# A change to a kernel

A Trainium2 kernel in raw Bass. Each change is traced through the code before it is run; then its result is given, and at the end why.

## The inputs

From the reference program:

~~~python
kernel_name = 'mk_metaformer_d1_conv_nhwc768_r2_e43b19'
~~~

The reference program's inputs, by name, type and shape:

~~~text
x: float32 [4, 32, 32, 384]
L0_conv_in_proj_w: float32 [384, 384]
L0_conv_conv_w: float32 [192, 1, 3, 3]
L0_conv_conv_b: float32 [192]
L0_conv_x_proj_w: float32 [4, 56, 192]
L0_conv_dt_projs_w: float32 [4, 192, 24]
L0_conv_dt_projs_b: float32 [4, 192]
L0_conv_A_logs: float32 [768, 16]
L0_conv_Ds: float32 [768]
L0_conv_out_norm_g: float32 [192]
L0_conv_out_norm_b: float32 [192]
L0_conv_out_proj_w: float32 [384, 192]
L0_ffn_Wg: float32 [8, 384]
L0_ffn_bg: float32 [8]
L0_ffn_W1: float32 [8, 469, 384]
L0_ffn_W2: float32 [8, 469, 384]
L0_ffn_W3: float32 [8, 384, 469]
~~~

## The kernel

This version passes the check below. Parts that the changes do not touch are left out, as marked.

~~~python
from contextlib import ExitStack
import concourse.bass as bass
from concourse import mybir
F32 = mybir.dt.float32
BF16 = mybir.dt.bfloat16
I32 = mybir.dt.int32
U32 = mybir.dt.uint32
ALU = mybir.AluOpType
ACT = mybir.ActivationFunctionType
AX_X = mybir.AxisListType.X
P = 128
NB, HH, WW, DM = 4, 32, 32, 384
L = HH * WW
DI, NS, R, ND = 192, 16, 24, 4
PAIRS = NB // 2
CG = 3
KC = DM // P
TT = L // P
HALF = 512
NE, F = 8, 469
FC = 4
TOK = NB * L
TILES = TOK // P
NT = TILES + NE
PW = WW + 2
# ... lines 26 to 32 stand in the diff
MEAN, RSTD = DM, DM + 1
MAX_LOG = 80.5
F_LAST = F - (FC - 1) * P
def build(nc, x, w_in, conv_w, conv_b, w_xd, w_dt, bias_row, a_log, d_skip, ln_g, ln_b, w_out,
          w_gate, b_gate, w1, w2, w3, sel, ident_d, half_ones, tri_d, out):
    ctx = ExitStack()
    with ctx:
# ... lines 40 to 43 left out
        def sems(*ns):
            return [sem(n) for n in ns]
        z_dram = nc.dram_tensor("z_dram", [P, CG * L], F32, kind="Internal").ap()
        bc_dram = nc.dram_tensor("bc_dram", [ND, 4 * NS, L], F32, kind="Internal").ap()
        step_dram = nc.dram_tensor("step_dram", [ND, 2, P, CG * L], F32, kind="Internal").ap()
        t_dram = nc.dram_tensor("t_dram", [TOK, ROW], F32, kind="Internal").ap()
        ident = sb("ident", [P, P])
# ... lines 51 to 66 left out
        ARENA = 51640
        arena = sb("arena", [P, ARENA])
        top = [0]
        def carve(n):
            at = top[0]
            top[0] += n
            assert top[0] <= ARENA, top[0]
            return arena[:, at:at + n]
        GL = CG * L
        g3 = lambda ap: ap.rearrange("p (j l) -> p j l", j=CG)
        xin = [carve(GL).rearrange("p (t c) -> p t c", t=TT) for _ in range(2)]
        ring_at = top[0]
        X3 = [carve(CG * HALF).rearrange("p (j l) -> p j l", j=CG) for _ in range(IN_ARENA)]
        xd = [carve(L) for _ in range(2)]
        bc_at = top[0]
        Bs = [carve(HALF) for _ in range(B_RING)]
        Cs = [carve(HALF) for _ in range(C_RING)]
# ... lines 84 to 88 left out
        steps = [[carve(CG * HALF).rearrange("p (j l) -> p j l", j=CG) for _ in range(2)] for _ in range(2)]
        top[0] = post_at + 2 * TT * ROW + L
# ... lines 91 to 94 left out
        A = carve(ND * CG * NS).rearrange("p (k j n) -> p k j n", k=ND, j=CG)
        wout = carve(2 * DM).rearrange("p (c m) -> p c m", c=2)
        cw = carve(CG * 9).rearrange("p (j t) -> p j t", j=CG)
        cb = carve(CG)
        brow = carve(1)
        dsk = carve(ND * CG).rearrange("p (k j) -> p k j", k=ND)
# ... lines 101 to 106 stand in the diff
        delta3, du3 = ([g3(t) for t in ts_] for ts_ in (delta, du))
        xc3, y3 = g3(xc), g3(y)
        yT3 = delta3[0]
        xnT = [arena[:, ring_at + b * GL:ring_at + (b + 1) * GL].rearrange("p (k l) -> p k l", k=KC)
               for b in range(2)]
        pad_at = ring_at + 2 * GL
        padf = arena[:, pad_at:pad_at + CG * PW * PW]
# ... lines 114 to 116 left out
        tap = [arena[:, taps_at + i * L:taps_at + (i + 1) * L] for i in range(2)]
        win = du[0][:, 0:KC * DM].rearrange("p (k m) -> p k m", k=KC)
        zs = arena[:, taps_at + 2 * L:taps_at + 2 * L + GL]
        zs3 = g3(zs)
# ... lines 121 to 126 stand in the diff
        wdt = y[:, CG * ND * P:2 * CG * ND * P].rearrange("p (k j m) -> p k j m", k=ND, j=CG)
        top[0] = post_at
        trow = carve(2 * TT * ROW).rearrange("p (t c) -> p t c", t=2 * TT)
        row_of = trow.rearrange("p (t b) c -> p t b c", b=2)
# ... lines 131 to 136 left out
        tn = [arena[:, xc_at + i * DM:xc_at + (i + 1) * DM] for i in range(4)]
        tnT = [arena[:, xc_at + (4 + i) * DM:xc_at + (5 + i) * DM].rearrange("p (k m) -> p k m", k=KC)
# ... lines 139 to 174 left out
        xsT = [carve(KC * P).rearrange("p (k m) -> p k m", k=KC) for _ in range(2)]
        act1 = [carve(F) for _ in range(2)]
        hid = [carve(F) for _ in range(2)]
        hidT = [carve(FC * P).rearrange("p (k m) -> p k m", k=FC) for _ in range(2)]
        yo = [carve(DM) for _ in range(2)]
# ... lines 180 to 182 left out
        psum = ctx.enter_context(nc.psum_tensor("psum", [P, 8, HALF], F32))
        bank = [psum[:, i, :] for i in range(8)]
        Yps, dups, dA = psum[:, 0:CG, :], psum[:, CG:2 * CG, :], [bank[6], bank[7]]
        V3 = [psum[:, 2 + 2 * j:4 + 2 * j, :].rearrange("p h n -> p (h n)") for j in range(CG)]
        s_const, s_setup, s_vset, s_alog = sems("const_loaded", "setup_done", "dve_setup", "a_log_clamped")
        s_x = sems("x_loaded_0", "x_loaded_1")
        s_var, s_std, s_xn, s_xTps, s_xT, s_win, s_proj, s_xh, s_z, s_zst, s_pad, s_conv, s_xc, s_xcr = sems(
# ... lines 190 to 192 left out
        (s_wprep, s_xdps, s_xd, s_vps, s_abs, s_e, s_ln, s_u, s_vread, s_relu, s_delta,
         s_delta_v, s_du) = sems(
# ... lines 195 to 198 left out
        s_b = [sem(f"b_loaded_{u}") for u in range(B_RING)]
        s_c = [sem(f"c_loaded_{u}") for u in range(C_RING)]
        s_dst = sems("delta_stored_0", "delta_stored_1")
        s_dust = sems("du_stored_0", "du_stored_1")
        s_steps = sems("step_loaded_0", "step_loaded_1")
# ... lines 204 to 209 stand in the diff
        s_xr = sems("x_again_0", "x_again_1")
        s_ops, s_t, s_tv, s_ts, s_cols, s_tn, s_tTps, s_tT, s_gps, s_gate, s_tst = sems(
            "out_in_psum", "t_ready", "t_var_ready", "t_std_ready", "row_columns", "tn_ready",
            "tnT_in_psum", "tnT_ready", "gate_in_psum", "gate_ready", "t_stored")
        s_prod, s_taps, s_vch, s_ach, s_iota = sems(
            "tap_product", "taps_summed", "dve_chain", "act_chain", "iotas_ready")
        s_wl, s_hot, s_cum, s_slot, s_tile, s_num, s_sorted, s_first = sems(
# ... lines 217 to 219 left out
        s_yst = sems("y_tile_stored_0", "y_tile_stored_1")
        s_gap, s_xnn, s_eTps, s_eT, s_h, s_sil, s_hid, s_hTps, s_hT, s_yps, s_yo = sems(
# ... lines 222 to 224 left out
        BY_POOL = CG - 1
        ORDER = (0, BY_POOL, 1)
        GROUPS = 2 * TT // 4
        STEPS = ND * 2 * NS
# ... lines 229 to 237 stand in the diff
        @block.sync
        def _(sp):
# ... lines 240 to 246 stand in the diff
            sp.dma_start(win, w_in).then_inc(s_win, 16)
            for dst, src in ((mean_w[:, :], half_ones), (tri[:, :], tri_d), (A, a_log),
                             (cw, conv_w), (cb, conv_b), (brow, bias_row), (dsk, d_skip), (lng, ln_g),
                             (lnb, ln_b), (wout, w_out), (wg[:, :, :], w_gate),
                             (bg[:, :], b_gate.partition_broadcast(P))):
                sp.dma_start(dst, src).then_inc(s_const, 16)
            for p in range(PAIRS):
# ... lines 254 to 270 left out
                def load_steps(g):
                    kk, _, half, _, _ = place(g * NS)
                    count = 16 * (2 * p + kk // 2 + 1)
                    sp.wait_ge(s_dst[kk % 2], count)
                    sp.wait_ge(s_dust[kk % 2], count)
                    for q in range(2):
                        src = g3(step_dram[kk, q])[:, :, half * HALF:(half + 1) * HALF]
                        sp.dma_start(steps[g % 2][q], src).then_inc(s_steps[g % 2], 16)
                def load_rows(s, to, row, loaded):
                    kk, _, half, n, _ = place(s)
                    for b in range(2):
# ... lines 282 to 292 stand in the diff
                        sp.wait_ge(s_hc, c - C_RING + 1)
                    load_rows(s, Cs[c % C_RING], 2 * NS, s_c[c % C_RING])
                for i in range(ND):
                    sp.wait_ge(s_xd, 2 * (ND * p + i + 1))
                    sp.dma_start(bc_dram[PREP[i]], xd[i % 2][64:128, :]).then_inc(s_bcst[i], 16)
                    if i:
                        store_steps(i - 1)
                    if i == 2:
                        load_steps(0)
# ... lines 302 to 309 stand in the diff
                for s in range(STEPS):
                    kk, g, _, n, first = place(s)
                    if n == 0 and first and kk + 1 < ND:
                        sp.wait_ge(s_bcst[kk + 1], 16 * (p + 1))
# ... lines 314 to 329 stand in the diff
                x_again(0)
                x_again(1)
                if p + 1 == PAIRS:
                    sp.wait_ge(s_var2, 2 * PAIRS)
                    for k in range(KC):
                        sp.dma_start(W1[:, k, :], w1[k]).then_inc(s_wl, 16)
                for g in range(GROUPS):
                    sp.wait_ge(s_cols, GROUPS * p + g + 1)
                    for b in range(2):
                        at = (2 * p + b) * L + 2 * g * P
                        sp.dma_start(t_dram[at:at + 2 * P, :].rearrange("(t q) c -> q t c", q=P),
                                     row_of[:, 2 * g:2 * g + 2, b, :]).then_inc(s_tst, 16)
                    if p + 1 == PAIRS and g < KC:
                        sp.dma_start(W2[:, g, :], w2[g]).then_inc(s_wl, 16)
            sp.wait_ge(s_ops, 16 * PAIRS)
# ... lines 345 to 348 left out
        def _(g):
# ... lines 350 to 354 left out
            for p in range(PAIRS):
                if p:
                    g.wait_ge(s_xfree, STEPS * p)
                    g.memset(padf, 0.0).then_inc(s_pad, 1)
                for t in range(1, 9):
# ... lines 360 to 362 left out
                    g.tensor_tensor(acc3[:, BY_POOL, :], acc3[:, BY_POOL, :], tap[t % 2], ALU.add).then_inc(s_taps, 1)
                for i, kk in enumerate(PREP):
                    if i >= 2:
                        g.wait_ge(s_dust[i % 2], 16 * (2 * p + 1))
                    for j in range(CG):
                        n, d = CG * (ND * p + i) + j + 1, delta3[i % 2][:, j, :]
                        if i < ND - 1:
                            done = CG * ((ND - 1) * p + i) + j + 1
                            g.wait_ge(s_relu, n)
                            g.wait_ge(s_ln, n)
                            g.tensor_tensor(d, d, g3(ln_e)[:, j, :], ALU.add).then_inc(s_delta, 1)
                            g.wait_ge(s_delta, done)
                        else:
                            g.wait_ge(s_delta_v, CG * p + j + 1)
                        g.tensor_tensor(du3[i % 2][:, j, :], d, (xc3 if kk < 2 else xcT3)[:, j, :], ALU.mult)\
                         .then_inc(s_du, 1)
                def input_of(s):
# ... lines 380 to 397 stand in the diff
                        g.wait_ge(s_state, states_before(c + 1))
                    x = X3[c % RING]
                    g.tensor_tensor(x, x, Cs[c % C_RING][:, None, :].to_broadcast([P, CG, HALF]), ALU.mult)\
                     .then_inc(s_hc, 1)
                g.wait_ge(s_zld, 16 * (p + 1))
                for h in range(2):
                    cs = slice(h * HALF, (h + 1) * HALF)
                    g.wait_ge(s_yg, 2 * CG * p + CG * h + 1)
                    for b in range(2):
                        src = slice(64 * b, 64 * b + 64)
                        ins = g.tensor_tensor(yz3[0:64, b, cs], y3[src, 0, cs], g3(z2)[src, 0, cs], ALU.mult)
                    ins.then_inc(s_yzp, 1)
            g.wait_ge(s_ops, 16 * PAIRS)
# ... lines 411 to 414 left out
            g.iota(block_no, [[2 * TT, PAIRS], [1, TT], [TT, 2]], base=0, channel_multiplier=0, **small_ok)\
# ... lines 416 to 418 left out
            g.tensor_tensor(number_of[:, :, 0, :], in_tile, block_no[:, :, None].to_broadcast([P, TILES, NT]),
                            ALU.mult).then_inc(s_num, 1)
            g.wait_ge(s_tst, 16 * 2 * GROUPS * PAIRS)
            g.wait_ge(s_first, 1)
            def load_rows(k, rows):
                g.indirect_dma_start(xs[k], None, t_dram, bass.IndirectOffsetOnAxis(rows, 0)).then_inc(s_xs[k], 16)
            for k in range(4):
                load_rows(k, first_rows[:, k:k + 1])
            def store_rows(n, k, more):
                g.wait_ge(s_gap, n + 1)
                g.wait_ge(s_yo, n + 1)
                g.tensor_tensor(gap[:, k:k + 1], one[:, :], one[:, :], ALU.mult).then_inc(s_gap, 1)
# ... lines 431 to 442 left out
        def _(a):
            count = [0]
            def own(ins):
                count[0] += 1
                ins.then_inc(s_ach, 1)
                a.wait_ge(s_ach, count[0])
            def norm_std(p, b):
                cols = slice(b * TT, (b + 1) * TT)
                a.wait_ge(s_var, 2 * p + b + 1)
                a.activation(rstd_in[:, cols], rstd_in[:, cols], ACT.Sqrt).then_inc(s_std, 1)
            for p in range(PAIRS):
# ... lines 454 to 463 left out
                def xh_out(q):
                    j, h = ORDER[q // 2], q % 2
                    a.wait_ge(s_proj, p * 12 + q + 1)
                    a.activation(pad[:, j, 1 + 16 * h:17 + 16 * h, 1:1 + WW],
                                 bank[2 + q].rearrange("p (h w) -> p h w", w=WW), ACT.Copy).then_inc(s_xh, 1)
                def z_out(q):
                    a.wait_ge(s_proj, p * 12 + 6 + q + 1)
                    j, h = q // 2, q % 2
                    a.activation(zs3[:, j, h * HALF:(h + 1) * HALF], bank[2 + q], ACT.Silu).then_inc(s_z, 1)
                def product(t):
                    src = pad[:, BY_POOL, t // 3:t // 3 + HH, t % 3:t % 3 + WW]
                    if t == 0:
                        a.wait_ge(s_xh, p * 6 + 4)
                        a.activation(acc3[:, BY_POOL, :].rearrange("p (h w) -> p h w", w=WW), src, ACT.Identity,
                                     bias=cb[:, BY_POOL:BY_POOL + 1], scale=cw[:, BY_POOL, 0:1]).then_inc(s_prod, 1)
# ... lines 479 to 481 left out
                    a.activation(tap[t % 2].rearrange("p (h w) -> p h w", w=WW), src, ACT.Copy,
                                 scale=cw[:, BY_POOL, t:t + 1]).then_inc(s_prod, 1)
# ... lines 484 to 512 left out
                if p == 0:
                    a.wait_ge(s_alog, 1)
                    own(a.activation(A, A, ACT.Exp))
                    own(a.mul(A, A, -1.0))
                def xd_out(i):
                    c = ND * p + i
                    if i >= 2:
                        a.wait_ge(s_vps, CG * (c - 1))
                        a.wait_ge(s_bcst[i - 2], 16 * (p + 1))
                    for h in range(2):
# ... lines 523 to 528 stand in the diff
                for i in range(ND):
                    c, par = ND * p + i, i % 2
                    E3 = g3(E[par])
                    if i >= 2:
                        a.wait_ge(s_relu, CG * (c - 1))
                    for j in range(CG):
# ... lines 535 to 545 stand in the diff
                        a.wait_ge(s_e, n)
                        if i:
                            a.wait_ge(s_relu, n - CG)
# ... lines 549 to 562 stand in the diff
                                 scale=A[:, KORDER[kk], j, n:n + 1]).then_inc(s_dA, 1)
                def keep_state(s):
                    kk, _, _, n, _ = place(s)
                    c = STEPS * p + s
                    at = 0 if KORDER[kk] >= 2 else HALF - 1
                    a.wait_ge(s_scan, CG * (c + 1))
                    a.activation(state[:, n, :], X3[c % RING][:, :, at], ACT.Copy).then_inc(s_state, 1)
                def y_out(g):
                    kk, _, half, _, _ = place(g * NS)
                    cs, rows = slice(half * HALF, (half + 1) * HALF), slice(16 * half, 16 * half + 16)
                    a.wait_ge(s_xfree, STEPS * p + (g + 1) * NS)
                    if kk % 2 == 0:
                        a.activation((yT3 if kk else y3)[:, :, cs], Yps, ACT.Copy).then_inc(s_yev, 1)
                        return
                    for j in range(CG):
                        to = (y3 if kk == 3 else yT3)[:, j, :].rearrange("p (v u) -> p u v", v=WW)[:, rows, :]
                        ins = a.activation(to, Yps[:, j, :].rearrange("p (u v) -> p u v", v=WW), ACT.Copy)
# ... lines 580 to 598 stand in the diff
                    a.wait_ge(s_yc, 2 * p + h + 1)
                    a.activation(sq3[:, :, cs], y3[:, :, cs], ACT.Square).then_inc(s_sq, 1)
                for h in range(2):
# ... lines 602 to 616 stand in the diff
                            n = 16 * p + q
                            a.wait_ge(s_tTps, n + 1)
                            if q >= 2:
                                a.wait_ge(s_gps, n - 1)
                            a.activation(tnT[q % 2], bank[q % 2][:, 0:KC * P].rearrange("p (k m) -> p k m", k=KC),
                                         ACT.Copy).then_inc(s_tT, 1)
# ... lines 623 to 625 left out
            def xsT_out(n, u):
                a.wait_ge(s_eTps, n + 1)
                a.activation(xsT[u], bank[0][:, 0:KC * P].rearrange("p (k m) -> p k m", k=KC), ACT.Copy)\
# ... lines 629 to 643 left out
        def _(v):
            count = [0]
            def own(ins):
                count[0] += 1
                ins.then_inc(s_vch, 1)
                v.wait_ge(s_vch, count[0])
            v.memset(eps5[:, :], 1e-5)
            v.memset(one[:, :], 1.0).then_inc(s_vset, 1)
            def norm_stats(p, b):
                rows = range(b * TT, (b + 1) * TT)
                v.wait_ge(s_x[b], 16 * (p + 1))
                for q in rows:
                    ins = v.bn_stats(small_in[:, q, :], xin[b][:, q - b * TT, :])
                own(ins)
                for q in rows:
                    ins = v.bn_aggr(mv_in[:, q, :], small_in[:, q, :])
                own(ins)
                v.tensor_scalar(rstd_in[:, b * TT:(b + 1) * TT], mv_in[:, b * TT:(b + 1) * TT, 1], 1e-6, None,
                                ALU.add).then_inc(s_var, 1)
            def norm_rows(p, b):
                cols = slice(b * TT, (b + 1) * TT)
                v.wait_ge(s_std, 2 * p + b + 1)
                own(v.reciprocal(rstd_in[:, cols], rstd_in[:, cols]))
                for t in range(TT):
                    q = b * TT + t
                    v.tensor_scalar(xin[b][:, t, :], xin[b][:, t, :], mv_in[:, q, 0:1], rstd_in[:, q:q + 1],
                                    ALU.subtract, ALU.mult).then_inc(s_xn, 1)
            for p in range(PAIRS):
# ... lines 672 to 675 left out
                if p == 0:
                    v.wait_ge(s_const, 16 * N_CONST)
                    v.tensor_scalar(A, A, MAX_LOG, None, ALU.min).then_inc(s_alog, 1)
# ... lines 679 to 696 left out
                for i in range(ND):
# ... lines 698 to 705 left out
                    for j in range(CG):
                        v.wait_ge(s_u, CG * c + j + 1)
                        u3, e3 = g3(one_e)[:, j, :], g3(E[par])[:, j, :]
                        own(v.scalar_tensor_tensor(u3, u3, -1.0, e3, ALU.add, ALU.subtract))
                        d = delta3[par][:, j, :]
                        v.tensor_tensor(d, d, u3, ALU.subtract).then_inc(s_relu, 1)
                        if i == ND - 1:
                            v.wait_ge(s_relu, CG * c + j + 1)
                            v.wait_ge(s_ln, CG * c + j + 1)
                            v.tensor_tensor(d, d, g3(ln_e)[:, j, :], ALU.add).then_inc(s_delta_v, 1)
                v.wait_ge(s_ln, CG * ND * (p + 1))
                v.wait_ge(s_delta_v, CG * (p + 1))
                v.wait_ge(s_delta, CG * (ND - 1) * (p + 1))
                v.wait_ge(s_relu, CG * ND * (p + 1))
                v.wait_ge(s_du, CG * ND * (p + 1))
                def input_of(s):
# ... lines 722 to 753 stand in the diff
                    v.tensor_tensor(y3[:, :, cs], y3[:, :, cs],
                                    bank[h][:, None, :].to_broadcast([P, CG, HALF]), ALU.subtract)\
                     .then_inc(s_yc, 1)
                def scale(h):
                    cs = slice(h * HALF, (h + 1) * HALF)
                    v.wait_ge(s_std2, 2 * p + h + 1)
                    own(v.reciprocal(std[:, cs], std[:, cs]))
                    v.wait_ge(s_sq, 2 * p + h + 1)
                    v.tensor_tensor(y3[:, :, cs], y3[:, :, cs], std[:, None, cs].to_broadcast([P, CG, HALF]),
                                    ALU.mult).then_inc(s_yn, 1)
                def times_z(h):
                    cs = slice(h * HALF, (h + 1) * HALF)
                    v.wait_ge(s_yg, 2 * CG * p + CG * h + 2)
                    for b in range(2):
                        src = slice(64 * b, 64 * b + 64)
                        v.tensor_tensor(yz3[64:128, b, cs], y3[src, 1, cs], g3(z2)[src, 1, cs], ALU.mult)
                    v.wait_ge(s_yg, 2 * CG * p + CG * h + 3)
                    v.tensor_tensor(yz3[:, 2, cs], y3[:, 2, cs], g3(z2)[:, 2, cs], ALU.mult).then_inc(s_yz, 1)
                scale(0)
                scale(1)
# ... lines 774 to 779 stand in the diff
                v.wait_ge(s_yzp, 2 * (p + 1))
                for g in range(GROUPS):
                    rows, cols = range(4 * g, 4 * g + 4), slice(4 * g, 4 * g + 4)
                    for q in rows:
                        v.wait_ge(s_ops, 16 * p + q + 1)
                        v.tensor_tensor(trow[:, q, 0:DM], bank[4 + q % 4][:, 0:DM], trow[:, q, 0:DM], ALU.add)\
# ... lines 786 to 793 left out
                    v.tensor_scalar(rstd[:, cols], mv[:, cols, 1], 1e-5, None, ALU.add).then_inc(s_tv, 1)
                    v.wait_ge(s_ts, GROUPS * p + g + 1)
                    own(v.reciprocal(rstd[:, cols], rstd[:, cols]))
                    for q in rows:
                        if q >= 4:
                            v.wait_ge(s_tTps, 16 * p + q - 3)
                        v.tensor_scalar(tn[q % 4], trow[:, q, 0:DM], mv[:, q, 0:1], rstd[:, q:q + 1],
                                        ALU.subtract, ALU.mult).then_inc(s_tn, 1)
                    v.tensor_copy(trow[:, cols, MEAN], mv[:, cols, 0])
                    v.tensor_copy(trow[:, cols, RSTD], rstd[:, cols]).then_inc(s_cols, 1)
                    if p + 1 < PAIRS:
# ... lines 805 to 807 left out
                v.tensor_tensor(gate[:, p * 2 * TT:(p + 1) * 2 * TT, :],
                                bank[2][:, 0:2 * TT * NE].rearrange("p (t e) -> p t e", e=NE),
                                bg[:, None, :].to_broadcast([P, 2 * TT, NE]), ALU.add).then_inc(s_gate, 1)
            v.wait_ge(s_gate, PAIRS)
# ... lines 812 to 818 left out
            v.tensor_tensor(hot, bc(rev), best[:, :, None].to_broadcast(E3), ALU.is_equal).then_inc(s_hot, 1)
# ... lines 820 to 841 left out
            v.tensor_tensor(in_tile, iota_n[:, None, :].to_broadcast([P, TILES, NT]),
                            tile_f[:, :, None].to_broadcast([P, TILES, NT]), ALU.is_equal).then_inc(s_tile, 1)
            v.tensor_tensor(in_place, iota_m[:, None, :].to_broadcast([P, TILES, P]),
                            place_f[:, :, None].to_broadcast([P, TILES, P]), ALU.is_equal).then_inc(s_num, 1)
            v.wait_ge(s_tile, 1)
            v.tensor_scalar(number_of[:, :, 1, :], in_tile, lane[:, :], None, ALU.mult).then_inc(s_num, 1)
# ... lines 848 to 856 left out
            v.tensor_scalar(first_rows[:, :], number1[:, 0:4], -1.0, 0.0, ALU.add, ALU.max).then_inc(s_first, 1)
# ... lines 858 to 861 left out
            def norm(n, k, f):
# ... lines 863 to 865 left out
                v.tensor_scalar(xn[k % 2], xs[k][:, 0:DM], xs[k][:, MEAN:MEAN + 1], xs[k][:, RSTD:RSTD + 1],
                                ALU.subtract, ALU.mult).then_inc(s_xnn, 1)
            def gated(n, k):
# ... lines 869 to 871 left out
                v.tensor_tensor(hid[u], act1[u], bank[3 + u][:, 0:F], ALU.mult).then_inc(s_hid, 1)
# ... lines 873 to 879 left out
            def y_out(n, k, stored):
# ... lines 881 to 884 left out
                at = slice(n, n + 1) if isinstance(n, int) else bass.ds(n, 1)
                v.tensor_scalar(move[:, k:k + 1, :], moves[:, at, :], 0.0, None, ALU.add)
                v.tensor_tensor(yo[u], bank[6 + u][:, 0:DM], xs[k][:, 0:DM], ALU.add).then_inc(s_yo, 1)
# ... lines 888 to 908 left out
        def _(pe):
# ... lines 910 to 912 left out
            for p in range(PAIRS):
                if p:
                    pe.wait_ge(s_tT, 16 * p)
                for b in range(2):
                    for k in range(KC):
                        for h in range(2):
                            q = (b * KC + k) * 2 + h
                            pe.wait_ge(s_xn, p * 16 + b * TT + 4 * h + 4)
                            if q >= 2:
                                pe.wait_ge(s_xT, p * 12 + q - 1)
                            for t in range(4):
                                ins = pe.transpose(bank[q % 2][:, t * P:(t + 1) * P],
                                                   xin[b][:, h * 4 + t, k * P:(k + 1) * P], ident[:, :])
                            ins.then_inc(s_xTps, 1)
                pe.wait_ge(s_xT, p * 12 + 12)
                pe.wait_ge(s_win, p * 16 + 16)
                if p:
                    pe.wait_ge(s_gate, p)
                for g in range(12):
# ... lines 932 to 936 left out
                    for k in range(KC):
                        for b in range(2):
                            ins = pe.matmul(bank[2 + g % 6][64 * b:64 * b + 64, :],
                                            win[:, k, j * 64:(j + 1) * 64],
                                            xnT[b][:, k, h * HALF:(h + 1) * HALF], start=(k == 0), stop=(k == KC - 1))
                    ins.then_inc(s_proj, 1)
                pe.wait_ge(s_wprep, 32 * (p + 1))
                def xd_rows(i):
                    kk, c = PREP[i], ND * p + i
# ... lines 946 to 951 stand in the diff
                                pe.wait_ge(s_xcr if kk < 2 else s_xc, CG * p + w + 1)
# ... lines 953 to 963 stand in the diff
                        if i:
                            pe.wait_ge(s_vread, CG * (c - 1) + j + 1)
                        for h in range(2):
                            ins = pe.matmul(bank[2 + 2 * j + h], wdt[0:64, KORDER[PREP[i]], j, :],
# ... lines 968 to 974 stand in the diff
                    if p or g:
                        pe.wait_ge(s_yev, GROUPS_OF_PAIR * p + g)
                    for j in range(CG):
                        lhs, src = (skipw[:, j, :], xc3) if kk == 0 else (ident[:, :], y3 if kk == 1 else yT3)
                        pe.matmul(bank[j], lhs, src[:, j, cs], start=True, stop=False, skip_group_check=True)
# ... lines 980 to 985 stand in the diff
                        ins = pe.matmul(bank[j], ident[:, :], X3[c % RING][:, j, :],
                                        start=False, stop=(n == NS - 1), skip_group_check=True)
                    ins.then_inc(s_xfree, 1)
# ... lines 989 to 996 stand in the diff
                        ins = pe.matmul(bank[h], mean_w[:, :], y3[:, j, h * HALF:(h + 1) * HALF],
                                        start=(j == 0), stop=(j == CG - 1))
                    ins.then_inc(s_mean, 1)
                for h in range(2):
                    pe.wait_ge(s_sq, 2 * p + h + 1)
                    for j in range(CG):
                        ins = pe.matmul(bank[2 + h], mean_w[:, :], sq3[:, j, h * HALF:(h + 1) * HALF],
                                        start=(j == 0), stop=(j == CG - 1))
                    ins.then_inc(s_var2, 1)
                def project(q):
# ... lines 1007 to 1009 left out
                    tokens = slice(q // 2 * P, (q // 2 + 1) * P)
# ... lines 1011 to 1013 left out
                    for b in range(2):
                        half = slice(64 * b, 64 * b + 64)
                        pe.matmul(bank[4 + (q + b) % 4][:, 0:DM], yz3[half, 2, tokens], wout[half, 1, :],
                                  start=False, stop=True).then_inc(s_ops, 1)
                def rows_to_channels(q):
# ... lines 1019 to 1021 left out
                    for k in range(KC):
                        ins = pe.transpose(bank[q % 2][:, k * P:(k + 1) * P], tn[q % 4][:, k * P:(k + 1) * P],
                                           ident[:, :])
# ... lines 1025 to 1056 left out
            def fetch_expert(n, u):
                at = expert_i[0:1, n:n + 1] if isinstance(n, int) else expert_i[0:1, bass.ds(n, 1)]
# ... lines 1059 to 1117 left out
def kernel(**inputs):
# ... lines 1119 to 1128 left out
    w_in = np.ascontiguousarray(a["conv_in_proj_w"].T.reshape(KC, P, 2 * DI).transpose(1, 0, 2))
# ... lines 1130 to 1157 left out
    arrays = dict(
        x=np.ascontiguousarray(a["x"].reshape(NB, L, DM)),
        w_in=w_in,
# ... lines 1161 to 1185 left out
~~~

## The check

Each version is built for the chip and then run in the instruction-level simulator with its race detector on. The run must end, and the outputs must be finite and agree with the reference within bounds. A version can fail by a data race, a semaphore race, a deadlock, NaN or inf, wrong values, a read of memory that it has not written, or a refusal by the build. The simulator fills memory that was never written with NaN and refuses most reads of bytes that still belong to an earlier tile. The race detector takes semaphore waits and drains, with what follows from them, as order. Queue order serves between TensorE's matmuls and transposes, except in the row-tile case below; on another engine it does not order a compute instruction's write after an earlier compute instruction's read, whatever the distance. It also counts as data races, when nothing orders them, two engines on one PSUM bank and 32-partition quadrant, reads included; two matmuls from different row tiles of one tiling mode into one bank and quadrant; and two Pool instructions in which different Q7 cores both read or both write the same 16 partitions, the cores being counted from each operand's start partition. A wait on an engine's compute instruction covers its earlier compute instructions. Most reads of SBUF or PSUM bytes last written under another tensor's name are refused, padding included.

## Change 1, to the kernel above

~~~diff
--- before.py
+++ after.py
@@ -26,7 +26,14 @@
 IN_ARENA = 5
 RING, B_RING, C_RING = 7, 4, 6
 GROUPS_OF_PAIR = 4 * 2
-BY_GPSIMD = (1, 4, 7, 10, 13)
+MAKER = "PDADPDADPDADPDAA"
+BY_SCALAR = (2, 6, 10, 14, 15)
+LAST_D = 13
+SCALED = {15: ((2, 0, 3),), 0: ((2, 3, 8),), 3: ((6, 0, 3),), 4: ((6, 3, 8),), 6: ((10, 0, 5),),
+          8: ((10, 5, 8), (14, 0, 2)), 10: ((14, 2, 7),), 11: ((14, 7, 8),), 12: ((15, 0, 5),), 13: ((15, 5, 8),)}
+LAG = 3
+B_AHEAD = 5
+LB = HALF // P
 KORDER = (0, 2, 1, 3)
 PREP = (0, 1, 2, 3)
 ROW = DM + 2
@@ -101,6 +108,7 @@
         lng = carve(CG)
         lnb = carve(CG)
         skipw = carve(CG * P).rearrange("p (j m) -> p j m", j=CG)
+        BT = carve(ND * TT * 2 * len(BY_SCALAR)).rearrange("p (k t b n) -> p k t b n", k=ND, t=TT, b=2)
         state = carve(NS * CG).rearrange("p (n j) -> p n j", n=NS)
         X3 += [xcT[:, i * CG * HALF:(i + 1) * CG * HALF].rearrange("p (j l) -> p j l", j=CG)
                for i in range(RING - IN_ARENA)]
@@ -121,6 +129,10 @@
         assert taps_at + 2 * L + GL <= bc_at + (B_RING + C_RING) * HALF
         xcT3 = g3(xcT)
         E = [arena[:, b * GL:(b + 1) * GL] for b in range(2)]
+        duT = arena[:, 0:CG * HALF]
+        scaled = [arena[:, (1 + u) * CG * HALF:(2 + u) * CG * HALF] for u in range(2)]
+        blocks = lambda ap: ap.rearrange("p (j t b c) -> p j t b c", j=CG, t=LB, b=2)
+        dAs = [arena[:, 3 * CG * HALF + j * HALF:3 * CG * HALF + (j + 1) * HALF] for j in range(CG)]
         one_e = arena[:, ring_at:ring_at + GL]
         ln_e = arena[:, ring_at + GL:ring_at + 2 * GL]
         wxd = y[:, 0:CG * ND * P].rearrange("p (k j m) -> p k j m", k=ND, j=CG)
@@ -204,6 +216,9 @@
         s_dups, s_dA, s_dbv, s_dbp, s_scan, s_state, s_hc, s_xfree, s_yev, s_skipw = sems(
             "du_in_psum", "dA_ready", "input_of_dve", "input_of_pool", "scan_done", "state_kept", "hc_ready",
             "x_slot_free", "y_taken", "skip_weights")
+        s_btps, s_bt, s_duTps, s_duT, s_scaled, s_dAs, s_inT = sems(
+            "b_columns_in_psum", "b_columns_ready", "duT_in_psum", "duT_ready", "scaled_ready",
+            "dA_in_sbuf", "input_in_psum")
         s_mean, s_yc, s_sq, s_var2, s_std2, s_yn, s_yg, s_zld, s_yz, s_yzp = sems(
             "mean_in_psum", "yc_ready", "sq_ready", "var_in_psum",
             "std2_ready", "yn_ready", "yg_ready", "z_loaded", "yz_ready", "yz_of_pool_ready")
@@ -229,9 +244,10 @@
         def place(s):
             kk, first = s // (2 * NS), (s // NS) % 2 == 0
             return kk, s // NS, int(first == (KORDER[kk] >= 2)), s % NS, first
-        def inputs_before(c, by_pool):
-            of_pool = c // NS * len(BY_GPSIMD) + sum(n < c % NS for n in BY_GPSIMD)
-            return of_pool if by_pool else c - of_pool
+        def inputs_before(c, maker):
+            return c // NS * MAKER.count(maker) + MAKER[:c % NS].count(maker)
+        def rows_before(c):
+            return c - inputs_before(c, "A")
         def states_before(c):
             return c // (2 * NS) * NS + min(c % (2 * NS), NS)
         block = ctx.enter_context(nc.Block())
@@ -240,7 +256,6 @@
             def load_x(p):
                 for b in range(2):
                     sp.dma_start(xin[b], x[2 * p + b].rearrange("(t q) c -> q t c", q=P)).then_inc(s_x[b], 16)
-                sp.dma_start(win, w_in).then_inc(s_win, 16)
             sp.dma_start(xin[0], x[0].rearrange("(t q) c -> q t c", q=P)).then_inc(s_x[0], 16)
             sp.dma_start(ident[:, :], ident_d).then_inc(s_const, 16)
             sp.dma_start(xin[1], x[1].rearrange("(t q) c -> q t c", q=P)).then_inc(s_x[1], 16)
@@ -282,11 +297,13 @@
                         src = bc_dram[kk, row + NS * b + n, half * HALF:(half + 1) * HALF]
                         sp.dma_start(to[64 * b:64 * b + 64, :], src.partition_broadcast(64)).then_inc(loaded, 16)
                 def load_b(s):
-                    c = STEPS * p + s
-                    if s >= B_RING:
-                        by_pool = (s - B_RING) % NS in BY_GPSIMD
-                        sp.wait_ge(s_dbp if by_pool else s_dbv, inputs_before(c - B_RING + 1, by_pool))
-                    load_rows(s, Bs[c % B_RING], 0, s_b[c % B_RING])
+                    r = rows_before(STEPS * p + s)
+                    before = [q for q in range(s) if MAKER[q % NS] != "A"]
+                    if len(before) >= B_RING:
+                        q = before[-B_RING]
+                        maker = MAKER[q % NS]
+                        sp.wait_ge(s_dbp if maker == "P" else s_dbv, inputs_before(STEPS * p + q + 1, maker))
+                    load_rows(s, Bs[r % B_RING], 0, s_b[r % B_RING])
                 def load_c(s):
                     c = STEPS * p + s
                     if s >= C_RING:
@@ -302,8 +319,9 @@
                         load_steps(1)
                         sp.wait_ge(s_bcst[0], 16 * (p + 1))
                         sp.wait_ge(s_zst, 16 * (p + 1))
-                        for s in range(B_RING):
-                            load_b(s)
+                        for s in range(B_AHEAD):
+                            if MAKER[s] != "A":
+                                load_b(s)
                         for s in range(C_RING):
                             load_c(s)
                 store_steps(ND - 1)
@@ -314,16 +332,18 @@
                     if n == 2 and 0 < g < GROUPS_OF_PAIR - 1:
                         sp.wait_ge(s_scan, CG * (STEPS * p + g * NS))
                         load_steps(g + 1)
-                    if s + B_RING < STEPS:
-                        load_b(s + B_RING)
+                    if s + B_AHEAD < STEPS and MAKER[(s + B_AHEAD) % NS] != "A":
+                        load_b(s + B_AHEAD)
                     if s + C_RING < STEPS:
                         load_c(s + C_RING)
                     if s == 2 * NS:
                         sp.wait_ge(s_xfree, STEPS * p + NS + 1)
                         sp.dma_start(z2, z_dram).then_inc(s_zld, 16)
                     if s == 4 * NS and p + 1 < PAIRS:
-                        load_x(p + 1)
+                        sp.dma_start(win, w_in).then_inc(s_win, 16)
                 sp.wait_ge(s_scan, CG * STEPS * (p + 1))
+                if p + 1 < PAIRS:
+                    load_x(p + 1)
                 def x_again(b):
                     sp.dma_start(row_of[:, :, b, 0:DM],
                                  x[2 * p + b].rearrange("(t q) c -> q t c", q=P)).then_inc(s_xr[b], 16)
@@ -380,18 +400,19 @@
                     _, gr, _, n, _ = place(s)
                     c = STEPS * p + s
                     g.wait_ge(s_steps[gr % 2], 32 * (GROUPS_OF_PAIR // 2 * p + gr // 2 + 1))
-                    g.wait_ge(s_b[c % B_RING], 32 * (c // B_RING + 1))
+                    r = rows_before(c)
+                    g.wait_ge(s_b[r % B_RING], 32 * (r // B_RING + 1))
                     if c >= RING:
                         g.wait_ge(s_xfree, c - RING + 1)
-                    g.tensor_tensor(X3[c % RING], steps[gr % 2][1], Bs[c % B_RING][:, None, :].to_broadcast([P, CG, HALF]),
+                    g.tensor_tensor(X3[c % RING], steps[gr % 2][1], Bs[r % B_RING][:, None, :].to_broadcast([P, CG, HALF]),
                                     ALU.mult).then_inc(s_dbp, 1)
                 for s in range(STEPS):
                     kk, _, _, n, first = place(s)
                     c = STEPS * p + s
-                    if s + 2 < STEPS and (s + 2) % NS in BY_GPSIMD:
+                    if s == 0:
+                        input_of(0)
+                    if s + 2 < STEPS and MAKER[(s + 2) % NS] == "P":
                         input_of(s + 2)
-                    if s == 0 and 1 in BY_GPSIMD:
-                        input_of(1)
                     g.wait_ge(s_c[c % C_RING], 32 * (c // C_RING + 1))
                     g.wait_ge(s_scan, CG * (c + 1))
                     if first:
@@ -523,6 +544,11 @@
                         cs = slice(h * HALF, (h + 1) * HALF)
                         a.wait_ge(s_xdps, 2 * c + h + 1)
                         a.activation(xd[i % 2][:, cs], bank[h], ACT.Identity, bias=brow).then_inc(s_xd, 1)
+                def b_columns(i):
+                    c, cols = ND * p + i, bank[0].rearrange("p (t b n) -> p t b n", t=TT, b=4)[:, :, 0:2, :]
+                    a.wait_ge(s_btps, c + 1)
+                    a.activation(BT[:, PREP[i], :, :, 0:4], cols[:, :, :, 2:15:4], ACT.Copy)
+                    a.activation(BT[:, PREP[i], :, :, 4], cols[:, :, :, 15], ACT.Copy).then_inc(s_bt, 1)
                 if p:
                     a.wait_ge(s_tst, 16 * 2 * GROUPS)
                 xd_out(0)
@@ -535,11 +561,13 @@
                         a.wait_ge(s_vps, CG * c + j + 1)
                         a.activation(E3[:, j, :], V3[j], ACT.Abs).then_inc(s_abs, 1)
                     if 0 < i < ND - 1:
+                        b_columns(i)
                         xd_out(i + 1)
                     for j in range(CG):
                         a.wait_ge(s_abs, CG * c + j + 1)
                         a.activation(E3[:, j, :], E3[:, j, :], ACT.Exp, scale=-1.0).then_inc(s_e, 1)
                     if i == 0:
+                        b_columns(0)
                         xd_out(1)
                     for j in range(CG):
                         n = CG * c + j + 1
@@ -549,14 +577,39 @@
                             a.wait_ge(s_delta, CG * ((ND - 1) * p + i - 1) + j + 1)
                         a.activation(g3(one_e)[:, j, :], E3[:, j, :], ACT.Identity, bias=one[:, :]).then_inc(s_u, 1)
                         a.activation(g3(ln_e)[:, j, :], E3[:, j, :], ACT.Ln, bias=one[:, :]).then_inc(s_ln, 1)
+                b_columns(ND - 1)
+                def duT_out(g):
+                    a.wait_ge(s_duTps, GROUPS_OF_PAIR * p + g + 1)
+                    a.wait_ge(s_scaled, 2 * LB * inputs_before(STEPS * p + g * NS, "A"))
+                    a.activation(duT.rearrange("p (j l) -> p j l", j=CG), dups, ACT.Copy).then_inc(s_duT, 1)
+                def scale_duT(s, first, last):
+                    kk, g, half, n, _ = place(s)
+                    c = STEPS * p + s
+                    index = inputs_before(c, "A")
+                    a.wait_ge(s_duT, GROUPS_OF_PAIR * p + g + 1)
+                    a.wait_ge(s_bt, ND * (p + 1))
+                    if index >= 2:
+                        a.wait_ge(s_inT, CG * (index - 1))
+                    for t in range(first, last):
+                        k, b = t // 2, t % 2
+                        a.activation(blocks(scaled[index % 2])[:, :, k, b, :], blocks(duT)[:, :, k, b, :], ACT.Copy,
+                                     scale=BT[:, kk, LB * half + k, b, BY_SCALAR.index(n):BY_SCALAR.index(n) + 1])\
+                         .then_inc(s_scaled, 1)
                 def du_to_psum(g):
                     a.wait_ge(s_steps[g % 2], 32 * (GROUPS_OF_PAIR // 2 * p + g // 2 + 1))
-                    if p or g:
-                        a.wait_ge(s_dbv, inputs_before(STEPS * p + g * NS, False))
+                    a.wait_ge(s_duT, GROUPS_OF_PAIR * p + g + 1)
                     a.activation(dups, steps[g % 2][1], ACT.Copy).then_inc(s_dups, 1)
                 def exp(s, j):
                     kk, g, _, n, _ = place(s)
-                    e = CG * (STEPS * p + s) + j
+                    c = STEPS * p + s
+                    e = CG * c + j
+                    if MAKER[n] == "A":
+                        if inputs_before(c, "A"):
+                            last = c - 1 if MAKER[n - 1] == "A" else c - 4
+                            a.wait_ge(s_scan, CG * last + j + 1)
+                        a.activation(dAs[j], steps[g % 2][0][:, j, :], ACT.Exp,
+                                     scale=A[:, KORDER[kk], j, n:n + 1]).then_inc(s_dAs, 1)
+                        return
                     if e >= 2:
                         a.wait_ge(s_scan, e - 1)
                     a.activation(dA[e % 2], steps[g % 2][0][:, j, :], ACT.Exp,
@@ -580,19 +633,28 @@
                     ins.then_inc(s_yev, 1)
                 a.wait_ge(s_vread, CG * ND * (p + 1))
                 a.wait_ge(s_dst[0], 16 * (2 * p + 2))
+                a.wait_ge(s_relu, CG * ND * (p + 1))
                 for s in range(STEPS):
                     kk, g, _, n, first = place(s)
-                    if s == 0:
-                        du_to_psum(0)
+                    todo = [(g * NS + m if m > n else (g + 1) * NS + m, f, l) for m, f, l in SCALED.get(n, ())]
                     if n == NS - 1 and g + 1 < GROUPS_OF_PAIR:
                         du_to_psum(g + 1)
                     exp(s, 0)
                     exp(s, 1)
+                    if s == 0:
+                        duT_out(0)
+                        du_to_psum(0)
+                        scale_duT(BY_SCALAR[0], 0, 3)
                     if s and place(s - 1)[4]:
                         keep_state(s - 1)
                     exp(s, 2)
                     if n == 2 and g:
                         y_out(g - 1)
+                    for m, f, l in todo:
+                        if m < STEPS:
+                            scale_duT(m, f, l)
+                    if n == NS - 2 and g + 1 < GROUPS_OF_PAIR:
+                        duT_out(g + 1)
                 y_out(GROUPS_OF_PAIR - 1)
                 for h in range(2):
                     cs = slice(h * HALF, (h + 1) * HALF)
@@ -602,15 +664,15 @@
                     a.wait_ge(s_var2, 2 * p + h + 1)
                     a.activation(std[:, h * HALF:(h + 1) * HALF], bank[2 + h], ACT.Sqrt, bias=eps5[:, :])\
                      .then_inc(s_std2, 1)
+                for h in range(2):
+                    cs = slice(h * HALF, (h + 1) * HALF)
+                    a.wait_ge(s_yn, 2 * p + h + 1)
+                    for j in range(CG):
+                        a.activation(y3[:, j, cs], y3[:, j, cs], ACT.Identity, bias=lnb[:, j:j + 1],
+                                     scale=lng[:, j:j + 1]).then_inc(s_yg, 1)
                 if p + 1 < PAIRS:
                     for b in range(2):
                         norm_std(p + 1, b)
-                for h in range(2):
-                    cs = slice(h * HALF, (h + 1) * HALF)
-                    a.wait_ge(s_yn, 2 * p + h + 1)
-                    for j in range(CG):
-                        a.activation(y3[:, j, cs], y3[:, j, cs], ACT.Identity, bias=lnb[:, j:j + 1],
-                                     scale=lng[:, j:j + 1]).then_inc(s_yg, 1)
                 for g in range(GROUPS + 1):
                     if g:
                         for q in range(4 * g - 4, 4 * g):
@@ -722,32 +784,39 @@
                     _, g, _, _, _ = place(s)
                     c = STEPS * p + s
                     v.wait_ge(s_dups, GROUPS_OF_PAIR * p + g + 1)
-                    v.wait_ge(s_b[c % B_RING], 32 * (c // B_RING + 1))
+                    r = rows_before(c)
+                    v.wait_ge(s_b[r % B_RING], 32 * (r // B_RING + 1))
                     if c >= RING:
                         v.wait_ge(s_xfree, c - RING + 1)
-                    v.tensor_tensor(X3[c % RING], dups, Bs[c % B_RING][:, None, :].to_broadcast([P, CG, HALF]),
+                    v.tensor_tensor(X3[c % RING], dups, Bs[r % B_RING][:, None, :].to_broadcast([P, CG, HALF]),
                                     ALU.mult).then_inc(s_dbv, 1)
                 def scans(s):
                     kk, _, _, n, first = place(s)
                     c, way = STEPS * p + s, -1 if KORDER[kk] >= 2 else 1
-                    by_pool = n in BY_GPSIMD
-                    v.wait_ge(s_dbp if by_pool else s_dbv, inputs_before(c + 1, by_pool))
+                    maker = MAKER[n]
+                    if maker == "A":
+                        if c >= RING:
+                            v.wait_ge(s_xfree, c - RING + 1)
+                    else:
+                        v.wait_ge(s_dbp if maker == "P" else s_dbv, inputs_before(c + 1, maker))
                     if not first:
                         v.wait_ge(s_state, states_before(c - NS + 1))
                     for j in range(CG):
-                        x = X3[c % RING][:, j, ::way]
-                        v.wait_ge(s_dA, CG * c + j + 1)
-                        v.tensor_tensor_scan(x, dA[(CG * c + j) % 2][:, ::way], x,
-                                             0.0 if first else state[:, n, j:j + 1], ALU.mult, ALU.add)\
-                         .then_inc(s_scan, 1)
-                input_of(0)
+                        x, ring = X3[c % RING][:, j, ::way], dA[(CG * c + j) % 2][:, ::way]
+                        if maker == "A":
+                            count = CG * inputs_before(c, "A") + j + 1
+                            v.wait_ge(s_dAs, count)
+                            v.wait_ge(s_inT, count)
+                            decay, given = dAs[j][:, ::way], ring
+                        else:
+                            v.wait_ge(s_dA, CG * rows_before(c) + j + 1)
+                            decay, given = ring, x
+                        v.tensor_tensor_scan(x, decay, given, 0.0 if first else state[:, n, j:j + 1],
+                                             ALU.mult, ALU.add).then_inc(s_scan, 1)
                 for s in range(STEPS):
-                    if s + 1 < STEPS and (s + 1) % NS not in BY_GPSIMD:
+                    if s + 1 < STEPS and MAKER[(s + 1) % NS] == "D":
                         input_of(s + 1)
                     scans(s)
-                if p + 1 < PAIRS:
-                    norm_stats(p + 1, 0)
-                    norm_stats(p + 1, 1)
                 for h in range(2):
                     cs = slice(h * HALF, (h + 1) * HALF)
                     v.wait_ge(s_mean, 2 * p + h + 1)
@@ -774,6 +843,9 @@
                 v.wait_ge(s_zld, 16 * (p + 1))
                 times_z(0)
                 times_z(1)
+                if p + 1 < PAIRS:
+                    norm_stats(p + 1, 0)
+                    norm_stats(p + 1, 1)
                 for b in range(2):
                     v.wait_ge(s_xr[b], 16 * (p + 1))
                 v.wait_ge(s_yz, 2 * (p + 1))
@@ -946,6 +1018,7 @@
                     src = xc3 if kk < 2 else xcT3
                     if i:
                         pe.wait_ge(s_xd, 2 * c)
+                        pe.wait_ge(s_bt, c)
                     for h in range(2):
                         for w, j in enumerate(ORDER):
                             if h == 0:
@@ -953,11 +1026,19 @@
                             ins = pe.matmul(bank[h], wxd[:, KORDER[kk], j, :], src[:, j, h * HALF:(h + 1) * HALF],
                                             start=(w == 0), stop=(w == CG - 1))
                         ins.then_inc(s_xdps, 1)
+                def b_columns(i):
+                    c = ND * p + i
+                    pe.wait_ge(s_xd, 2 * c + 2)
+                    for q in range(TT):
+                        ins = pe.transpose(bank[0][:, q * 64:(q + 1) * 64], xd[i % 2][64:128, q * P:(q + 1) * P],
+                                           ident[64:128, 64:128])
+                    ins.then_inc(s_btps, 1)
                 xd_rows(0)
                 pe.wait_ge(s_z, 6 * (p + 1))
                 for i in range(ND):
                     c = ND * p + i
                     if 0 < i < ND - 1:
+                        b_columns(i)
                         xd_rows(i + 1)
                     pe.wait_ge(s_xd, 2 * c + 2)
                     for j in range(CG):
@@ -968,7 +1049,9 @@
                                             xd[i % 2][0:64, h * HALF:(h + 1) * HALF], start=True, stop=True)
                         ins.then_inc(s_vps, 1)
                     if i == 0:
+                        b_columns(0)
                         xd_rows(1)
+                b_columns(ND - 1)
                 def open_sums(s):
                     kk, g, half, _, _ = place(s)
                     cs = slice(half * HALF, (half + 1) * HALF)
@@ -980,6 +1063,8 @@
                 def add_up(s):
                     n, c = s % NS, STEPS * p + s
                     if n == 0:
+                        if s == 0:
+                            pe.wait_ge(s_bt, ND * (p + 1))
                         open_sums(s)
                     pe.wait_ge(s_hc, c + 1)
                     for j in range(CG):
@@ -989,8 +1074,42 @@
                 pe.wait_ge(s_vread, CG * ND * (p + 1))
                 pe.wait_ge(s_xd, 2 * ND * (p + 1))
                 pe.wait_ge(s_skipw, 1)
+                def transpose_du(g):
+                    pe.wait_ge(s_steps[g % 2], 32 * (GROUPS_OF_PAIR // 2 * p + g // 2 + 1))
+                    if p or g:
+                        pe.wait_ge(s_dbv, inputs_before(STEPS * p + g * NS, "D"))
+                    for j in range(CG):
+                        for k in range(LB):
+                            ins = pe.transpose(dups[:, j, k * P:(k + 1) * P], steps[g % 2][1][:, j, k * P:(k + 1) * P],
+                                               ident[:, :])
+                    ins.then_inc(s_duTps, 1)
+                def transpose_input(s):
+                    c = STEPS * p + s
+                    index = inputs_before(c, "A")
+                    pe.wait_ge(s_scaled, 2 * LB * (index + 1))
+                    for j in range(CG):
+                        e = CG * c + j
+                        pe.wait_ge(s_scan, e - 1)
+                        for k in range(LB):
+                            at = (j * LB + k) * P
+                            ins = pe.transpose(dA[e % 2][:, k * P:(k + 1) * P], scaled[index % 2][:, at:at + P],
+                                               ident[:, :])
+                        ins.then_inc(s_inT, 1)
+                transpose_du(0)
+                added = 0
                 for s in range(STEPS):
-                    add_up(s)
+                    n, g = s % NS, s // NS
+                    if MAKER[n] == "A":
+                        transpose_input(s)
+                    if not (MAKER[n] == "A" and MAKER[(n + 1) % NS] == "A"):
+                        while added <= s - LAG:
+                            add_up(added)
+                            added += 1
+                    if n == LAST_D and g + 1 < GROUPS_OF_PAIR:
+                        transpose_du(g + 1)
+                while added < STEPS:
+                    add_up(added)
+                    added += 1
                 pe.wait_ge(s_yev, GROUPS_OF_PAIR * (p + 1))
                 for h in range(2):
                     for j in range(CG):
~~~

### Trace

1. The hunks in order.
 - Constants: `MAKER`, `BY_SCALAR`, `LAST_D`, `SCALED`, `LAG`, `B_AHEAD` and `LB` replace `BY_GPSIMD`.
 - SBUF: carve of `BT`; aliases `duT`, `scaled`, `dAs` over the start of the arena.
 - Seven new semaphores; `inputs_before` by maker, and `rows_before`.
 - SP: `win` load split from `load_x`; `load_b` indexed by rows; `load_x` moved after the last scan.
 - Pool: `input_of` for letter P.
 - ACT: `b_columns`, `duT_out`, `scale_duT`, `exp` with an A branch, a reordered step loop, `norm_std` moved.
 - DVE: `scans` with an A branch; `norm_stats` moved.
 - PE: `b_columns` in bank 0, `transpose_du` in banks 3 to 5, `transpose_input` in banks 6 and 7, lagged `add_up`.

2. Counts. `"PDADPDADPDADPDAA"` has P at 0, 4, 8, 12; D at 1, 3, 5, 7, 9, 11, 13; A at 2, 6, 10, 14, 15. That is 4 + 7 + 5 = 16, and `BY_SCALAR` and `LAST_D` match. `SCALED` gives n=2 the blocks 0-3 and 3-8; n=6 0-3, 3-8; n=10 0-5, 5-8; n=14 0-2, 2-7, 7-8; n=15 0-5, 5-8. Each totals 8 = `2 * LB`, so `s_scaled` reaches 8(index+1) as `transpose_input` expects.

3. Arena aliases. `GL` is 3072, and `xin` takes 0 to 6143. `duT` is 0-1535, `scaled` 1536-4607, `dAs` 4608-6143, all inside `xin`/`E`. DVE's reads of `E` close with the new `a.wait_ge(s_relu, CG * ND * (p + 1))`. The next pair's `load_x` follows `sp.wait_ge(s_scan, CG * STEPS * (p + 1))`, and the last A scan waited on `s_inT` and `s_dAs`, so the readers and writers there are finished.

4. `BT` size: 4 * 8 * 2 * 5 = 320 floats, 1280 bytes per partition. The total cannot be formed from the printed carves; growth is small. Its writes end in `s_bt`, and `scale_duT` waits `s_bt >= ND * (p + 1)`.

5. PE bank 0 in preparation: `b_columns(i)` waits `s_xd >= 2c+2`, so ACT has emptied both banks; `xd_rows(i+1)` waits `s_bt >= c` for the new c, which is the earlier column copy. The first `open_sums` waits `s_bt` for all four. Operands at partitions 64:128 with `ident[64:128, 64:128]` agree in start and size. PE transpose is fp32 into fp32 PSUM, which the Trainium skill's PSUM page allows.

6. Does `dAs[j]` get overwritten too early at n=2? `last = c - 1 if MAKER[n - 1] == "A" else c - 4`. For n=2 the previous A is n=15, which is c-3, not c-4, so the explicit wait is one step short. However `exp(s-1, 2)` for the D step before it waited `s_scan >= 3(c-1)+1`, beyond the 3(c-3)+3 needed. At c=18 that is 52 against 48. Closed by the neighbour's wait.

7. Banks 6 and 7. `transpose_input` waits `s_scan >= e-1`, so scan e-2, the last reader of `dA[e%2]`, has finished; at c=2, e=6, that is 5 scans. The next ACT `exp`, e=9, waits 8 scans, so scan 7, which read bank 7, is finished. DVE waits `s_inT` with `CG * inputs_before(c,"A") + j + 1`; ordinary steps use `CG * rows_before(c) + j + 1`, matching the increments of `s_dA`.

8. `dups` across groups. `transpose_du(g+1)` at n=13 waits `s_dbv >= 7(g+1)`, all D inputs of the group. `duT_out(g+1)` at n=14 waits `s_scaled >= 40(g+1)`, met since the last piece is at n=13. `du_to_psum(g+1)` at n=15 waits `s_steps` and `s_duT` before `exp(s, 0)`. Thus for groups 1 to 7 ACT has seen the step load before any `exp` of that group.

9. The first group. Question: what orders ACT's first `exp` after the load of `steps[0]`? `exp` reads `steps[g % 2][0][:, j, :]` and waits only on `s_scan` (when e >= 2) or, in the A branch, on an earlier scan; it has no wait on `s_steps`. Before the change `if s == 0: du_to_psum(0)` stood ahead of `exp(s, 0)`, and its `a.wait_ge(s_steps[0], ...)` covered the read. After the change the order at s=0 is `exp(s, 0)`, `exp(s, 1)`, then `duT_out(0)`, `du_to_psum(0)`. With p=0, e is 0 and 1, so these two activations have no wait of their own.

10. Could an earlier ACT wait imply that load? Before the loop stand `s_vread`, `s_dst[0] >= 16 * (2p + 2)` and `s_relu`. SP runs `load_steps(0)` at i == 2 and later stores the last deltas; `s_dst[0]` at 32 counts the stores of preparations 0 and 2. Even if a store is issued behind the load, the DMA page of the Trainium skill says completion is not FIFO per issuing engine, and only the full count says that a DMA's data has landed. `s_vread` and `s_relu` are DVE counts made before any use of `steps`. `b_columns(ND - 1)` waits `s_btps`, which PE raises after `s_xd`, not after `s_steps`. PE's `transpose_du(0)` and Pool's `input_of(0)` do wait `s_steps[0]`, but ACT learns of PE's only in `duT_out(0)`, after the two reads. Nothing closes it, as far as these waits on `s_steps[0]` show.

11. Size of it: `dma_start(steps[0][0], src).then_inc(s_steps[0], 16)` writes `[P, 3, 512]`; ACT reads columns j=0 and j=1 of that tile. For p=1, e=384 waits `s_scan >= 383`, which speaks of the previous pair's scans and again not of the new load. `exp(0, 2)` comes after `du_to_psum(0)` and is safe. If the load happened to be late the values would be stale or unwritten, but the race detector needs no bad timing.

12. Remaining places. `load_b` reuses a slot after the row `B_RING` rows back was consumed; at s=5, `before` is [0, 1, 3, 4], so it waits for step 0 by `s_dbp >= 1` and lands in slot 4 % 4 = 0. Rows 0, 1, 3, 4 are preloaded. `add_up` lagging by 3 with `RING` 7 keeps `s_xfree` advancing: at s=14 the pair A, A skips additions until s=15, then adds up to 12, which needs `hc` only to 13. No cycle appears.

13. Weighing. The likeliest fault is that two ACT reads of `steps[0][0]` precede every wait on `s_steps[0]`. Stale values or NaN would be a secondary result of the same fault. The forecast is a data race on the step tile at the first step of a pair.

Verdict before the run: it fails with a data race (chance of passing: 6 in 100).

### Result

The version deadlocked.

~~~text
DeadlockException: Deadlock detected!
simulate(): machine quiescent with 19 timeline(s) still parked — deadlock:
  core 0 I-10490: parked on SemWait { wait: SyncWait { sync_type: semaphore, id: 164, ant_name: Some("b_columns_ready"), wait_mode: sem_ge_imm, wait_value: Some(2), wait_reg: None }, receive_overhead_ns: 12 }
  core 0 I-1584: parked on SemWait { wait: SyncWait { sync_type: semaphore, id: 129, ant_name: Some("relu_ready"), wait_mode: sem_ge_imm, wait_value: Some(4), wait_reg: None }, receive_overhead_ns: 8 }
  core 0 I-3084: parked on SemWait { wait: SyncWait { sync_type: semaphore, id: 123, ant_name: Some("dt_in_psum"), wait_mode: sem_ge_imm, wait_value: Some(4), wait_reg: None }, receive_overhead_ns: 8 }
  core 0 I-6818: parked on SemWait { wait: SyncWait { sync_type: semaphore, id: 124, ant_name: Some("abs_ready"), wait_mode: sem_ge_imm, wait_value: Some(4), wait_reg: None }, receive_overhead_ns: 7 }
[cut]
~~~

## Trying a fix

The printed part of the message, cut after four timelines, names `b_columns_ready` >= 2: PE in `xd_rows(2)`, at c = 1 + 1, through `pe.wait_ge(s_bt, c)`. `dt_in_psum` >= 4 is ACT at i = 1, j = 0, waiting for `s_vps`. PE raises that count only after `xd_rows(2)` returns; ACT reaches `b_columns(1)` only after its Abs loop. The two wait on each other. Pool's `relu_ready` >= 4, and likely DVE's `abs_ready` >= 4, follow. The change set it off by putting ACT's `b_columns(i)` behind the Abs loop while PE must have bank 0 emptied first. A repair must empty bank 0 before ACT waits on `s_vps`; i = 2 has the same slip. Moving the call keeps PE's order. Steps 9 to 11 found a separate missing `s_steps[0]` wait, restored here.

~~~diff
--- before.py
+++ after.py
@@ -556,4 +556,6 @@
                     c, par = ND * p + i, i % 2
                     E3 = g3(E[par])
+                    if 0 < i < ND - 1:
+                        b_columns(i)
                     if i >= 2:
                         a.wait_ge(s_relu, CG * (c - 1))
@@ -562,5 +564,4 @@
                         a.activation(E3[:, j, :], V3[j], ACT.Abs).then_inc(s_abs, 1)
                     if 0 < i < ND - 1:
-                        b_columns(i)
                         xd_out(i + 1)
                     for j in range(CG):
@@ -640,4 +641,6 @@
                     if n == NS - 1 and g + 1 < GROUPS_OF_PAIR:
                         du_to_psum(g + 1)
+                    if s == 0:
+                        a.wait_ge(s_steps[0], 32 * (GROUPS_OF_PAIR // 2 * p + 1))
                     exp(s, 0)
                     exp(s, 1)
~~~

At i = 1 and 2 PE's transposes need only `s_xd` >= 2c + 2, which ACT raised an iteration earlier, so `s_bt` rises, `xd_rows(i + 1)` runs and `s_vps` follows. The added wait needs both loads of group 0, issued by SP at i == 2, and later increments of `s_steps[0]` come behind scans that follow it. The long step loop, not reached by the failed run, may hide another race in reused arena bytes; a pass is likelier than not. Chance of passing: 72 in 100.

The patched version passed the check.

The run confirms that the early column copy ends the deadlock; the patched version was not run on a chip. Moving the call cures it, but it is not the only repair. The try's "A repair must empty bank 0 before ACT waits on `s_vps`" is too strict: PE could instead do its `s_vps` work before `b_columns(i)` and `xd_rows(i + 1)`, as it does at i = 0. No run tested the added `s_steps[0]` wait alone. It may be more order than needed, and holds the first `exp` for both loads. At n = 2 the wait of step 6 is still one step short: `c - 3` would be exact there, while `c - 4` is right at n = 6, 10 and 14. The `abs_ready` reading rests on left-out lines.

## Why change 1 failed

The deciding rule comes from the code: each engine passes its waits in program order, so two waits that each need the other's later increment never end. Before the change `xd_rows(i + 1)` waited, besides the convolution counts `s_xcr` or `s_xc`, only for `s_xd`, which ACT had raised an iteration earlier, and nothing else stood in bank 0 between two preparations. At i=0 the new order is safe too, since PE does its `s_vps` work first. A chip would hang as well.

The trace in hindsight. Step 5 stopped short at "`xd_rows(i+1)` waits `s_bt >= c` for the new c, which is the earlier column copy". That sentence is true, and the wait protects bank 0, but the step assumed that the copy could happen. Step 12's "No cycle appears" is false: it looked only at the scan loop.

Steps 9 to 11 and 13 called a certain race on `steps[0]`, and the first try took it over. No run bears it out: the failing run stopped before those lines, and the patched version has the wait. Step 10's "Nothing closes it" is likely too strong. `a.wait_ge(s_dst[0], 16 * (2p + 2))` likely waits for a store that SP issues after `load_steps(0)`; the body of `store_steps` is left out. By the Trainium skill's DMA page a completion increment lands after every earlier write of its own DMA engine. On a chip a later store spread over all the engines that the load used would therefore cover the load; one on fewer would not. The data writes themselves give no such order: within one queue of one DMA engine a write is not ordered after an earlier write, and nothing is ordered across engines. An explicit wait on `s_steps[0]` depends on none of this.

To carry over. When a change adds a wait, find the increment that it needs and go back through the program order of the engine that makes it. Ask whether any wait on that way needs, directly or through other engines, something that the waiting engine does only after the new wait. In a loop, ask this for each iteration whose order differs: here i=0 is safe and i=1 is not.
